# Dense projection with merged weights, gated experts and label-chosen low-rank adapters

A Trainium2 kernel in raw Bass, and a series of changes to it. Each change is traced through the code, then its result is given.

The kernel first merges dense and low-rank weights into a matrix kept as a rounded part `p_hi` and a remainder `p_lo`, over 16 steps. It then runs 64 steps `q`, eight for each of eight batches, in which the Tensor engine sums `x_hi` times both parts and `x_lo` times `p_hi` into the PSUM banks `cols`. Beside this the Scalar and Vector engines quantise the input group by group from `xq`, compute router gates and copy finished tiles to `ost`, at slots set by tables such as `GROUPS`, `OUT` and `TAKE`. SP loads `xs` and stores the output, and Pool, for batches 1 to 7, loads `xq`, fills `x_hi` and completes `x_lo` by DMA. Each engine runs its own stream, and counted semaphores order the streams.

## The inputs

The reference program's inputs, by name, type and shape:

~~~text
x: float32 [8, 256, 1024]
condB_thresholds: float32 [8]
condB_deltas: float32 [8]
condB_zeropoints: float32 [8]
itok_B_0_2: int32 [8]
L0_ffn_router_w: float32 [4, 1024]
L0_ffn_A: float32 [4, 16, 1024]
L0_ffn_B: float32 [4, 1024, 16]
L1_cond_W: float32 [1024, 1024]
L1_cond_lora_A: float32 [5, 1024, 32]
L1_cond_lora_B_w: float32 [1024, 32]
L1_ffn_gate: float32 [8, 16]
L1_ffn_kernel: float32 [1024, 1024]
L1_ffn_bias: float32 [1024]
L1_ffn_lora_A: float32 [16, 32, 1024]
L1_ffn_lora_B: float32 [16, 1024, 32]
L1_ffn_lora_A_shared: float32 [32, 1024]
L1_ffn_lora_B_shared: float32 [1024, 32]
~~~

## The kernel

This version passes the check below. Parts that the changes do not touch are left out, as marked.

~~~python
import numpy as np
import concourse.bass as bass
from concourse import mybir
F32 = mybir.dt.float32
F32R = mybir.dt.float32r
I16 = mybir.dt.int16
I32 = mybir.dt.int32
U8 = mybir.dt.uint8
ALU = mybir.AluOpType
ACT = mybir.ActivationFunctionType
AX = mybir.AxisListType.X
P = 128
BATCH = 8
TOK = 256
TT = TOK // P
D = 1024
KT = D // P
G = 8
E, R0 = 4, 16
ER = E * R0
RT = ER + E
R = 32
NL = 16
RG = P // NL
NG = R // RG
LAB = 5
HALF = D // 2
HALVES = 2
STEPS = HALVES * KT
BG = P // R
LEVELS = 63.0
TOP_K = 2.0
ZSLOTS = 4
KPARTS = 4
WARM, WARMUPS = 256, 7
LORA0 = 4.0
LORA1 = 0.5
def build(nc, a, out_t, itok):
    arena = [(nc.sbuf_base + 31) // 32 * 32]
    def place(name, shape, dt, at=None, after=0):
        size = int(np.prod(shape[1:])) * mybir.dt.size(dt)
        size = (size + 31) // 32 * 32
        if at is None:
            at = arena[0]
            arena[0] += size
        t = nc.alloc_sbuf_tensor_at(name, shape, dt, offset=at + after)
        return t[:], at
# ... lines 48 to 115 left out
    t_dram = nc.dram_tensor("t_dram", (R, BATCH, D), F32).ap()
    u_dram = nc.dram_tensor("u_dram", (BATCH, P, KT, R), F32).ap()
    bank = [nc.alloc_psum_tensor(f"bank{i}", [P, HALF], F32)[:] for i in range(8)]
# ... lines 119 to 137 left out
    ab_hi_made, ab_lo_made = sem("ab_hi_made"), sem("ab_lo_made")
    xs_in, z_read = sem("xs_in"), sem("z_read")
    u_stored = [sem("u_stored0"), sem("u_stored1")]
    ub_in = [sem("ub_in0"), sem("ub_in1")]
# ... lines 142 to 150 left out
    vfull, v_lo_made, v_made, v_copied = sem("vfull"), sem("v_lo_made"), sem("v_made"), sem("v_copied")
    bwp_padded, bwp_hi_made, bwp_made = sem("bwp_padded"), sem("bwp_hi_made"), sem("bwp_made")
    t_made = sem("t_made")
    kfull, k_sum, kp_hi_made, kp_lo_made = sem("kfull"), sem("k_sum"), sem("kp_hi_made"), sem("kp_lo_made")
    w_hi_made, w_lo_made = sem("w_hi_made"), sem("w_lo_made")
    ufull, u_made = sem("ufull"), sem("u_made")
    ofull, p_hi_made, ofree = sem("ofull"), sem("p_hi_made"), sem("ofree")
    abs_made, levels_made, raised = sem("abs_made"), sem("levels_made"), sem("raised")
    valued, begun, masked, merged = sem("valued"), sem("begun"), sem("masked"), sem("merged")
    mid_made, gate_step, gap_made, exp_made = sem("mid_made"), sem("gate_step"), sem("gap_made"), sem("exp_made")
    gates_made = sem("gates_made")
    mg_made, mgt_full, mgt_made = sem("mg_made"), sem("mgt_full"), sem("mgt_made")
    x_hi_made, x_lo_made, x_hi_in, x_neg_made, x_lo_in = (
        sem(n) for n in ("x_hi_made", "x_lo_made", "x_hi_in", "x_neg_made", "x_lo_in"))
    bet_hi_made, bet_lo_made, bpfull, bp_made = sem("bet_hi_made"), sem("bet_lo_made"), sem("bpfull"), sem("bp_made")
    bp_lo_made, bp_copied = sem("bp_lo_made"), sem("bp_copied")
    mg_zeroed = sem("mg_zeroed")
    bufull, bu_made = sem("bufull"), sem("bu_made")
    zfull, zt_made = sem("zfull"), sem("zt_made")
    XPARTS = 2
    XK = KT // XPARTS
    RING = len(obank)
    CRING = len(cols)
    TILES = TT * HALVES
    AHEAD = 2
    LAGS = [(2, 4, 5, 6, 7, 9), (2, 3, 3, 4, 4, 5), (3, 4, 4, 5, 6, 8), (3, 6, 6, 7, 8, 10), (2, 5, 5, 6, 8, 9), (2, 3, 3, 3, 4, 5), (1, 2, 2, 4, 4, 5), (2, 2, 3, 3, 4, 6)]
    TAKEN = [0, 1, 0, 2, 2, 2, 1, 1, 1, 1, 1, 1, 1, 1, 1, 1, 1, 2]
    ORDER = [(c, g) for c in range(BATCH) for g in range(G)]
    SLOTS = STEPS + BATCH * KT
    LAST = STEPS + BATCH * KT - 8
    rest, room = len(ORDER) - AHEAD - sum(TAKEN), LAST + 1 - len(TAKEN)
    TAKEN += [(i + 1) * rest // room - i * rest // room for i in range(room)]
    TAKEN += [0] * (SLOTS - len(TAKEN))
    starts = [AHEAD + sum(TAKEN[:i]) for i in range(SLOTS + 1)]
    GROUPS = [ORDER[starts[i]:starts[i + 1]] for i in range(SLOTS)] + [[]]
    DONE = [max([-1] + [i for i in range(SLOTS) if (c, G - 1) in GROUPS[i]]) for c in range(BATCH)]
    MID, RANK, EXP, GATE, TURN, OUT = {}, {}, {}, {}, {}, {}
    for c, d in enumerate(DONE):
        mid_at, rank_at, exp_at, gate_at, turn_at, out_at = LAGS[c]
        MID[d + mid_at], RANK[d + rank_at], EXP[d + exp_at], GATE[d + gate_at], TURN[d + turn_at] = c, c, c, c, c
        OUT[d + out_at if c < ZSLOTS else max(d + out_at, STEPS + (c - ZSLOTS + 1) * KT)] = c
    OUT = {c: at for at, c in OUT.items()}
    OUT_AT = OUT
    OUT = {at: c for c, at in OUT_AT.items()}
    XAT, ZAT = (2, 4), 4
    V_AT = (4, 10)
    AB_PARTS = [(0, slice(0, D)), (1, slice(0, HALF)), (1, slice(HALF, D))]
    LOADS = STEPS - 2
    TLAG = 3
    def step_of(m):
        return m if m < KT else m + 2
    def load_of(n):
        return n if n < KT else 2 * KT - 1 - n if n < KT + 2 else n - 2
    def tile_of(n):
        return n if n < KT else STEPS - 1 - n
    def side(n):
        return n % 2 if n < KT else (n + 1) % 2
    def former(m):
        return {KT: KT - 1, KT + 1: KT - 2}.get(m, m - 2)
    ZEND = [max(b * KT - 1, OUT_AT[b] - STEPS, 1) for b in range(BATCH)]
    CLOSE = [max(b * KT + 1, ZEND[b] + 1) for b in range(BATCH)]
    LAG = 3
    TAKE = [max(2 * q + 1, CLOSE[q // TILES]) + LAG for q in range(BATCH * TILES)]
    def slot(b, j):
        return STEPS + b * KT + j
    HOMES = [[0, 1, 2, 3]]
    for c in range(1, BATCH):
        first, second, third, fourth = HOMES[-1]
        HOMES.append([third, fourth, second, first])
    def acc(c):
        return HOMES[c][0]
    def turn(c, g):
        return HOMES[c][0 if g == 0 else 1 + (g - 1) % 3]
    def group(g):
        return slice(G - 1 - g, G - g)
    x_v, w_v, k_v = a["xt"], a["w"], a["k"]
    KO = KT // KPARTS
    with nc.allow_non_contiguous_dma(reason="rows of 1 KB and small constants"), nc.Block() as block:
        @block.gpsimd
        def _(pool):
            def quant_input(c):
                if c == 1:
                    pool.wait_ge(w_in[0], 16 * 2)
                if c >= 2:
                    pool.wait_ge(levels_made, (c - 1) * G)
                    pool.wait_ge(abs_made, c - 1)
                pool.dma_start(xq[:, c % 2], x_v[c]).then_inc(xq_in[c % 2], 16)
            def x_split(c):
                if c == 1:
                    pool.wait_ge(ofull, STEPS)
                else:
                    pool.wait_ge(x_done, c - 1)
                pool.dma_start(x_hi[:, c % 2], x_v[c]).then_inc(x_hi_in, 16)
                for p in range(XPARTS):
                    part = slice(p * XK, (p + 1) * XK)
                    pool.wait_ge(x_neg_made, (c - 1) * XPARTS + p + 1)
                    pool.dma_start(x_lo[:, c % 2, part], x_v[c][:, part], accum_op=ALU.add).then_inc(x_lo_in, 16)
            for c in range(1, 4):
                quant_input(c)
            for c in range(1, BATCH):
                x_split(c)
                if c + 3 < BATCH:
                    quant_input(c + 3)
        @block.sync
        def _(sp):
            sp.dma_start(small, a["small"]).then_inc(small_in, 16)
            sp.dma_start(itok_sb, itok).then_inc(itok_in, 16)
            for g in range(NG):
                sp.dma_start(la[:, g], a["la"][:, g]).then_inc(lora_in[g], 16)
            sp.dma_start(bw, a["bw"]).then_inc(bw_in, 16)
            sp.dma_start(ab_raw, a["ab"]).then_inc(ab_in, 16)
            sp.dma_start(wst[0], w_v[0]).then_inc(w_in[0], 16)
            for i in range(KPARTS):
                sp.dma_start(kst[:, i * KO:(i + 1) * KO], k_v[0, :, i * KO:(i + 1) * KO]).then_inc(k_part_in[i], 16)
            sp.dma_start(ident_raw, a["ident"]).then_inc(ident_in, 16)
            sp.dma_start(bdmask, a["bdmask"]).then_inc(bdmask_in, 16)
            sp.dma_start(xq[:, 0], x_v[0]).then_inc(x_first_in, 16)
            sp.dma_start(wst[1], w_v[1]).then_inc(w_in[1], 16)
            sp.wait_ge(itok_in, 16)
# ... lines 270 to 277 left out
            def table_rows(g):
                sp.wait_ge(t_made, HALVES * (g + 1))
                at = g // 2 * 2 * R
                sp.dma_start(t_dram[g * RG:(g + 1) * RG].rearrange("r b d -> (r b) d"), tst[at:at + 2 * R, g % 2]).then_inc(t_stored[g], 16)
            def adapters(b):
                s = b % 2
                sp.dma_start(ub[:, s, :, 0:R], u_dram[b]).then_inc(ub_in[s], 16)
                sp.dma_start(ub[:, s, :, R:2 * R], a["al"][bass.ds(label[b], 1)].rearrange("o p k r -> p (o k) r")).then_inc(ub_in[s], 16)
            def rows(b):
                sp.dma_start(tb[0:R, b % 2], t_dram[:, b]).then_inc(tb_in[b % 2], 16)
            def u_store(i):
                sp.wait_ge(u_made, i + 1)
                sp.dma_start(u_dram[:, :, i].rearrange("b p r -> p b r"), ust[:, i % 2].rearrange("p (b r) -> p b r", b=BATCH)).then_inc(u_stored[i % 2], 16)
# ... lines 291 to 311 left out
            for s in range(2):
                sp.wait_ge(u_stored[s], 16 * KT // 2)
            sp.wait_ge(w_hi_made, LOADS - 1)
            sp.wait_ge(w_lo_made, LOADS - 1)
            sp.dma_start(bet, a["bet"]).then_inc(bet_in, 16)
            sp.wait_ge(w_hi_made, LOADS)
            sp.wait_ge(w_lo_made, LOADS)
            for b in range(2):
                adapters(b)
            sp.wait_ge(ofull, STEPS)
            sp.dma_start(xs, x_v[0]).then_inc(xs_in, 16)
            def xs_load(b):
                sp.wait_ge(x_lo_made, XPARTS)
                sp.wait_ge(z_read, b)
                sp.dma_start(xs, x_v[b]).then_inc(xs_in, 16)
                if b + 1 < BATCH:
                    adapters(b + 1)
            xs_load(1)
            for b in range(BATCH):
                if b + 2 < BATCH:
                    xs_load(b + 2)
                for t in range(TT):
                    if b + 1 < BATCH:
                        sp.wait_ge(taken, b * TILES + (t + 1) * HALVES)
                        sp.dma_start(out_t[b, t], ost[:, t]).then_inc(out_stored[t], 16)
                    else:
                        for h in range(HALVES):
                            at = slice(h * HALF, (h + 1) * HALF)
                            sp.wait_ge(taken, b * TILES + t * HALVES + h + 1)
                            sp.dma_start(out_t[b, t, :, at], ost[:, t, at]).then_inc(out_stored[t], 16)
                if b + 2 < BATCH:
                    sp.wait_ge(ofull, STEPS + (b + 1) * TILES)
                    rows(b + 2)
            for t in range(TT):
                sp.wait_ge(out_stored[t], 16 * (BATCH - 1 + HALVES))
        @block.scalar
        def _(act):
            def magnitude(c):
                if c:
                    act.wait_ge(masked, c * (G - 1))
                nc.scalar.activation(absx, xq[:, c % 2], ACT.Abs).then_inc(abs_made, 1)
            def levels(c, g):
                if g == 0 and c == 0:
                    act.wait_ge(x_first_in, 16)
                elif g == 0:
                    act.wait_ge(xq_in[c % 2], 16 * ((c + 1) // 2))
                if c * G + g >= 2:
                    act.wait_ge(raised, c * G + g - 1)
                nc.scalar.activation(level[:, g % 2], xq[:, c % 2], ACT.Copy, scale=inv[:, group(g)]).then_inc(levels_made, 1)
            def raise_levels(c, g):
                act.wait_ge(levels_made, c * G + g + 1)
                if g == 3 and c == 0:
                    act.wait_ge(ab_lo_made, len(AB_PARTS))
                if g == 3 and c:
                    act.wait_ge(mid_made, c)
                elif g >= 4:
                    act.wait_ge(merged, c * (G - 1) + g - 3)
                elif c and g < 3:
                    act.wait_ge(merged, c * (G - 1) + g - 2)
                nc.scalar.activation(val[:, turn(c, g)], level[:, g % 2], ACT.Relu, bias=shift[:, group(g)],
                                     scale=par[:, 1, group(g)]).then_inc(raised, 1)
            def quant(c, g):
                if g + 1 < G:
                    levels(c, g + 1)
                elif c + 1 < BATCH:
                    levels(c + 1, 0)
                raise_levels(c, g)
                if c and g == 0:
                    magnitude(c)
            def weight_hi(m):
                n = step_of(m)
                act.wait_ge(w_in[side(n)], 16 * (m // 2 + 1))
                if n >= 2:
                    act.wait_ge(ofull, n - 1)
                nc.scalar.activation(w_hi[side(n)], wst[side(n)], ACT.Copy).then_inc(w_hi_made, 1)
            def kp_split(h):
                for o in range(KT):
                    act.wait_ge(k_sum, h * KT + o + 1)
                    if h == 1 and o < KT - 1:
                        act.wait_ge(kp_read, o + 1)
                    elif h == 1:
                        act.wait_ge(ofull, KT)
                    if h == 1:
                        act.wait_ge(vfull, 1)
                    nc.scalar.activation(kp_hi[:, o], kst[:, o], ACT.Copy).then_inc(kp_hi_made, 1)
            def v_lo_rows(h):
                act.wait_ge(vfull, h + 1)
                for g in range(2):
                    act.wait_ge(t_stored[g], 16)
                nc.scalar.activation(tb[R:2 * R, 0, h * HALF:(h + 1) * HALF], vbank[h][0:R], ACT.Copy, scale=LORA1).then_inc(v_lo_made, 1)
            def v_copy():
                act.wait_ge(v_made, HALVES)
                nc.scalar.activation(tb[R:2 * R, 1], tb[R:2 * R, 0], ACT.Copy).then_inc(v_copied, 1)
            def bwp_hi():
                act.wait_ge(bw_in, 16)
                nc.scalar.activation(bwp_k[:, :, R:2 * R], bw[:, :, 0:R], ACT.Copy).then_inc(bwp_hi_made, 1)
            def gate_exp(c):
                act.wait_ge(gap_made, c + 1)
                nc.scalar.activation(expo, gap, ACT.Exp).then_inc(exp_made, 1)
            def gated_out(c):
                act.wait_ge(mgt_full, c + 1)
                if c >= ZSLOTS:
                    act.wait_ge(ofull, STEPS + (c - ZSLOTS + 1) * TILES)
                nc.scalar.activation(zt[2 * R:P, c % ZSLOTS], mgbank[ER:2 * ER, 0:TOK], ACT.Copy).then_inc(mgt_made, 1)
            def x_part(p):
                act.wait_ge(xs_in, 16)
                act.wait_ge(ofull, STEPS)
                part = slice(p * XK, (p + 1) * XK)
                nc.scalar.activation(x_hi[:, 0, part], xs[:, part], ACT.Copy).then_inc(x_hi_made, 1)
            def x_neg(c, p):
                act.wait_ge(x_hi_in, 16 * c)
                part = slice(p * XK, (p + 1) * XK)
                nc.scalar.activation(x_lo[:, c % 2, part], x_hi[:, c % 2, part].bitcast(F32), ACT.Copy, scale=-1.0).then_inc(x_neg_made, 1)
            def bu_out(c):
                act.wait_ge(bufull, c + 1)
                if c >= 2:
                    act.wait_ge(zfull, c - 1)
                nc.scalar.activation(bu[2 * R:P, c % 2], zbank[ER:2 * ER, TOK:TOK + 2 * R], ACT.Copy).then_inc(bu_made, 1)
            def bp_lo_out():
                for h in range(HALVES):
                    act.wait_ge(bpfull, h + 1)
                    for g in range(2, NG):
                        act.wait_ge(t_stored[g], 16)
                    nc.scalar.activation(tb[2 * R:P, 0, h * HALF:(h + 1) * HALF], sbank[h][0:ER], ACT.Copy).then_inc(bp_lo_made, 1)
            def bp_copy():
                act.wait_ge(bp_made, HALVES)
                nc.scalar.activation(tb[2 * R:P, 1], tb[2 * R:P, 0], ACT.Copy).then_inc(bp_copied, 1)
            def bias_hi():
                act.wait_ge(bias_in, 16)
                nc.scalar.activation(bias, bias_raw, ACT.Copy).then_inc(bias_hi_made, 1)
            def out_tile(n):
                c, (t, h) = n // TILES, divmod(n % TILES, HALVES)
                act.wait_ge(ofull, STEPS + n + 1)
                if c:
                    act.wait_ge(out_stored[t], 16 * c)
                nc.scalar.activation(ost[:, t, h * HALF:(h + 1) * HALF], cols[n % CRING], ACT.Copy).then_inc(taken, 1)
            def rows_out(n):
                g, h = divmod(n, HALVES)
                act.wait_ge(tfull, n + 1)
                at = g // 2 * 2 * R
                nc.scalar.activation(tst[at:at + 2 * R, g % 2, h * HALF:(h + 1) * HALF], tbank[g % 2][h * 2 * R:(h + 1) * 2 * R],
                                     ACT.Copy).then_inc(t_made, 1)
            for m in range(KT // 4):
                act.wait_ge(afull, m + 1)
# ... lines 456 to 461 left out
            for part in AB_PARTS:
                nc.scalar.activation(ab[(slice(None),) + part], ab_raw[(slice(None),) + part], ACT.Copy).then_inc(ab_hi_made, 1)
            weight_hi(0)
            kp_split(0)
            bwp_hi()
            act.wait_ge(ident_in, 16)
            nc.scalar.activation(ident, ident_raw, ACT.Copy).then_inc(ident_made, 1)
            def u_out(n):
                act.wait_ge(ufull, n + 1)
                if n >= 2:
                    act.wait_ge(u_stored[n % 2], 16 * (n // 2))
                nc.scalar.activation(ust[:, n % 2], ubank[n], ACT.Copy).then_inc(u_made, 1)
            act.wait_ge(tables, 1)
            def p_out(n):
                act.wait_ge(ofull, n + 1)
                h, i = n // KT, tile_of(n)
                nc.scalar.activation(p_hi[:, h, i], obank[n % RING], ACT.Copy).then_inc(p_hi_made, 1)
            levels(0, 0)
            raise_levels(0, 0)
# ... lines 481 to 492 left out
            for n in range(STEPS):
# ... lines 494 to 504 left out
                if n - 1 in V_AT:
                    v_lo_rows(V_AT.index(n - 1))
                if n - 3 == V_AT[1]:
                    v_copy()
                if n == STEPS - 1:
                    act.wait_ge(ofull, STEPS - 1)
                    act.wait_ge(bet_in, 16)
                    nc.scalar.activation(betp, bet, ACT.Copy).then_inc(bet_hi_made, 1)
                if n in OUT:
                    gated_out(OUT[n])
                if n == STEPS - 2:
                    bias_hi()
                if n == 0:
                    for c, g in GROUPS[0]:
                        quant(c, g)
                if 1 < n < KT - 1:
                    u_out(n)
                for c, g in GROUPS[n + 1]:
                    quant(c, g)
                if n in EXP:
                    gate_exp(EXP[n])
            p_out(STEPS - 1)
            for p in range(XPARTS):
                x_part(p)
            for c, g in GROUPS[STEPS + 1]:
                quant(c, g)
            bp_lo_out()
            bu_out(0)
            for q in range(BATCH * KT + LAG + 1):
                b, j = divmod(q, KT)
                if q - 1 in ZEND:
                    z = ZEND.index(q - 1)
                    act.wait_ge(zfull, z + 1)
                    if z >= ZSLOTS:
                        act.wait_ge(ofull, STEPS + (z - ZSLOTS + 1) * TILES)
                    nc.scalar.activation(zt[0:2 * R, z % ZSLOTS], zbank[0:2 * R, 0:TOK], ACT.Copy).then_inc(zt_made, 1)
                if q == 2:
                    bp_copy()
                for n in range(BATCH * TILES):
                    if TAKE[n] == q:
                        out_tile(n)
                if slot(b, j) in OUT:
                    gated_out(OUT[slot(b, j)])
                if 0 < q < BATCH * KT:
                    for c, g in GROUPS[slot(b, j) + 1]:
                        quant(c, g)
                if slot(b, j) in EXP:
                    gate_exp(EXP[slot(b, j)])
                if b + 1 < BATCH and j in XAT:
                    x_neg(b + 1, XAT.index(j))
                if b + 1 < BATCH and j == ZAT:
                    bu_out(b + 1)
            for n in range(BATCH * TILES):
                if TAKE[n] > BATCH * KT + LAG:
                    out_tile(n)
        @block.vector
        def _(dve):
            def value(c, g):
                dve.wait_ge(raised, c * G + g + 1)
                v = val[:, turn(c, g)]
                nc.vector.tensor_scalar(v, v, width[:, group(g)], unshift[:, group(g)], ALU.min, ALU.add).then_inc(valued, 1)
            def mask(c, g):
                if g == 1:
                    if c:
                        dve.wait_ge(merged, c * (G - 1))
                elif g >= 3:
                    dve.wait_ge(merged, c * (G - 1) + g - 2)
                nc.vector.tensor_scalar(inside[:, g % 2], absx, thr[:, group(g)], None, ALU.is_gt).then_inc(masked, 1)
            def merge(c, g):
                dve.wait_ge(valued, c * G + g + 1)
                dve.wait_ge(masked, c * (G - 1) + g)
                if g == 1:
                    dve.wait_ge(begun, c + 1)
                else:
                    dve.wait_ge(merged, c * (G - 1) + g - 1)
                nc.vector.copy_predicated(val[:, acc(c)], inside[:, g % 2], val[:, turn(c, g)]).then_inc(merged, 1)
            def begin(c):
                dve.wait_ge(valued, c * G + 1)
                dve.wait_ge(abs_made, c + 1)
                nc.vector.scalar_tensor_tensor(val[:, acc(c)], absx, thr[:, group(0)], val[:, acc(c)],
                                               ALU.is_gt, ALU.mult).then_inc(begun, 1)
            def quant(c, g):
                value(c, g)
                if g == 0:
                    begin(c)
                if g + 1 < G:
                    mask(c, g + 1)
                if g:
                    merge(c, g)
            def weight_lo(m):
                n = step_of(m)
                dve.wait_ge(w_hi_made, m + 1)
                if n >= 2:
                    dve.wait_ge(ofull, n - 1)
                nc.vector.tensor_tensor(w_lo[side(n)], wst[side(n)], w_hi[side(n)].bitcast(F32), ALU.subtract).then_inc(w_lo_made, 1)
            def v_add(h):
                dve.wait_ge(v_lo_made, h + 1)
                row = tb[R:2 * R, 0, h * HALF:(h + 1) * HALF]
                nc.vector.scalar_tensor_tensor(row, vbank[h][R:2 * R], LORA1, row, ALU.mult, ALU.add).then_inc(v_made, 1)
            def bp_add(h):
                dve.wait_ge(bp_lo_made, h + 1)
                at = slice(h * HALF, (h + 1) * HALF)
                nc.vector.tensor_tensor(tb[2 * R:P, 0, at], sbank[h][ER:2 * ER], tb[2 * R:P, 0, at], ALU.add).then_inc(bp_made, 1)
            def k_add(h, o):
                if h:
                    dve.wait_ge(k2_in, 16)
                else:
                    dve.wait_ge(k_part_in[o // KO], 16)
                dve.wait_ge(kfull, h * KT + o + 1)
                nc.vector.tensor_tensor(kst[:, o], kbank[h][o], kst[:, o], ALU.add).then_inc(k_sum, 1)
            def kp_lo_part(h):
                if h:
                    dve.wait_ge(vfull, 1)
                for o in range(KT):
                    dve.wait_ge(kp_hi_made, h * KT + o + 1)
                    nc.vector.tensor_tensor(kp_lo[:, o], kst[:, o], kp_hi[:, o].bitcast(F32), ALU.subtract).then_inc(kp_lo_made, 1)
# ... lines 621 to 633 left out
            GATE_STEPS = 10
            def then(ins, n):
                ins.then_inc(gate_step, 1)
                dve.wait_ge(gate_step, n)
            def order(c):
# ... lines 639 to 654 left out
                dve.wait_ge(gate_step, n + 5)
                nc.vector.tensor_tensor(beats, beats, ties, ALU.add).then_inc(gate_step, 1)
                dve.wait_ge(gate_step, n + 6)
                nc.vector.reduce_sum(rank, beats, AX).then_inc(gate_step, 1)
            def gate(c):
                n = c * GATE_STEPS
                mid = midbank[:, 0:TT * RT].rearrange("p (t m) -> p t m", t=TT)
                dve.wait_ge(exp_made, c + 1)
                dve.wait_ge(gate_step, n + 7)
                then(nc.vector.scalar_tensor_tensor(gates, rank, TOP_K, expo, ALU.is_lt, ALU.mult), n + 8)
                then(nc.vector.reduce_sum(total, gates, AX), n + 9)
                then(nc.vector.reciprocal(total, total), n + 10)
                nc.vector.scalar_tensor_tensor(gates, gates, LORA0, total.unsqueeze(2).to_broadcast([P, TT, E]),
                                               ALU.mult, ALU.mult).then_inc(gates_made, 1)
                dve.wait_ge(gates_made, c + 1)
                nc.vector.tensor_tensor(mg[:, :, ER:2 * ER].rearrange("p t (e r) -> p t e r", e=E), mid[:, :, 0:ER].rearrange("p t (e r) -> p t e r", e=E),
                                        gates.unsqueeze(3).to_broadcast([P, TT, E, R0]), ALU.mult).then_inc(mg_made, 1)
            def x_part(p):
                dve.wait_ge(x_hi_made, p + 1)
                part = slice(p * XK, (p + 1) * XK)
                nc.vector.tensor_tensor(x_lo[:, 0, part], xs[:, part], x_hi[:, 0, part].bitcast(F32),
                                        ALU.subtract).then_inc(x_lo_made, 1)
            for m in range(KT // 4, KT // 2):
                dve.wait_ge(afull, m + 1)
                for i in range(2):
                    last = nc.vector.tensor_copy(
                        aefft[:, 2 * m + i].rearrange("p (b g r) -> p b g r", b=BATCH, g=NG),
                        obank[m][:, i * BATCH * R:(i + 1) * BATCH * R].rearrange("p (g r b) -> p b g r", g=NG, b=BATCH))
                last.then_inc(afree_late, 1)
            def ab_lo(n):
                dve.wait_ge(ab_hi_made, n + 1)
                at = (slice(2 * R, 3 * R) if n else slice(R, 2 * R),) + AB_PARTS[n]
                nc.vector.tensor_tensor(ab[at], ab_raw[at], ab[at].bitcast(F32), ALU.subtract).then_inc(ab_lo_made, 1)
            ab_lo(0)
# ... lines 689 to 706 left out
            def ranks(k):
                if k in RANK:
                    order(RANK[k])
                if k in GATE:
                    gate(GATE[k])
            def p_out(n):
                dve.wait_ge(p_hi_made, n + 1)
                h, i = n // KT, tile_of(n)
                if n < KT:
                    dve.wait_ge(tfull, n // HALVES * HALVES + HALVES)
                nc.vector.tensor_tensor(p_lo[:, h, i], obank[n % RING], p_hi[:, h, i].bitcast(F32), ALU.subtract).then_inc(ofree, 1)
            for n in range(STEPS):
                if 1 < n < KT:
                    k_add(1, n - 2)
                if n == KT:
                    k_add(1, KT - 1)
                    kp_lo_part(1)
                if n and n + 1 < STEPS and n + 1 not in (KT, KT + 1):
                    weight_lo(load_of(n + 1))
                if n:
                    p_out(n - 1)
                if n - 1 in V_AT:
                    v_add(V_AT.index(n - 1))
                if n == STEPS - 1:
                    dve.wait_ge(bet_hi_made, 1)
                    nc.vector.tensor_tensor(betp[:, :, 0:ER], bet[:, :, 0:ER], betp[:, :, ER:2 * ER].bitcast(F32), ALU.subtract).then_inc(bet_lo_made, 1)
                if n == KT - 1:
                    k_add(1, n - 1)
                for c, g in GROUPS[n]:
                    quant(c, g)
                ranks(n)
            p_out(STEPS - 1)
            for p in range(XPARTS):
                x_part(p)
            dve.wait_ge(bias_hi_made, 1)
            nc.vector.tensor_tensor(bias[R:2 * R], bias_raw[R:2 * R], bias[R:2 * R].bitcast(F32),
                                    ALU.subtract).then_inc(bias_made, 1)
            for b in range(BATCH):
                for j in range(KT):
                    ranks(slot(b, j))
                    for c, g in GROUPS[slot(b, j)]:
                        quant(c, g)
                    if b == 0 and j == 0:
                        for h in range(HALVES):
                            bp_add(h)
        @block.tensor
        def _(pe):
            mm = nc.tensor.matmul
            gm = gmix.rearrange("p r b -> p (r b)")
            def keep_warm(n):
                for _ in range(n):
                    mm(obank[3][:, 0:WARM], warm[:, 0:P], warm, start=True, stop=True)
            pe.wait_ge(warm_made, 1)
            keep_warm(WARMUPS)
            pe.wait_ge(gmix_made, 1)
            def k_update(h, o):
                if h == 0 and o >= len(kfirst):
                    pe.wait_ge(k_sum, o - len(kfirst) + 1)
                elif h and o == 0:
                    pe.wait_ge(ab_lo_made, len(AB_PARTS))
                    pe.wait_ge(k_sum, KT)
                elif h and o == KT - 1:
                    pe.wait_ge(k_sum, KT + o - 1)
                elif h and o < KT - 2:
                    pe.wait_ge(k_sum, KT + o)
                elif h:
                    pe.wait_ge(t_made, HALVES * NG)
                mm(kbank[h][o], ab[:, 0, o * P:(o + 1) * P], ab[:, 1, h * HALF:(h + 1) * HALF],
                   start=True, stop=True).then_inc(kfull, 1)
            def v_product(h):
                pe.wait_ge(bwp_padded, 1)
                pe.wait_ge(t_made, NG * HALVES)
                pe.wait_ge(bwp_made, 1)
                pe.wait_ge(kp_lo_made, (h + 1) * KT)
                for o in range(KT):
                    mm(vbank[h][0:3 * R], bwp[:, 2 * R * o:2 * R * o + 3 * R], kp_hi[:, o], start=o == 0, stop=False)
                    last = mm(vbank[h][0:3 * R], bwp[:, 2 * R * o:2 * R * o + 3 * R], kp_lo[:, o], start=False, stop=o == KT - 1)
                last.then_inc(vfull, 1)
# ... lines 785 to 799 left out
            def u_product(n):
                pe.wait_ge(w_in[n % 2], 16 * (n // 2 + 1))
                if n >= 2:
                    pe.wait_ge(u_made, n)
                for o in range(KT):
                    if n == 0 and o == 2:
                        pe.wait_ge(ab_lo_made, 2)
                        for k in range(len(kfirst)):
                            k_update(0, k)
                    mm(ubank[n], wst[n % 2][:, o], aefft[:, o], start=o == 0, stop=False)
            def u_adapters(n):
                pe.wait_ge(alt_in, 16 * BATCH)
                pe.wait_ge(cbd_made, 1)
                for q in range(BATCH // BG):
                    last = mm(ubank[n][:, q * P:(q + 1) * P], alt[:, q, n * P:(n + 1) * P], cbd[:, q],
                              start=False, stop=q == BATCH // BG - 1)
                last.then_inc(ufull, 1)
            def table_product(n):
                g, h = divmod(n, HALVES)
                pe.wait_ge(lb_in[g], 16)
                if g == 0:
                    pe.wait_ge(cbd_made, 1)
                elif g == 1:
                    pe.wait_ge(k_sum, KT)
                else:
                    pe.wait_ge(t_made, HALVES * (g - 1))
                mm(tbank[g % 2][h * 2 * R:(h + 1) * 2 * R], gm, lb[:, g, h * HALF:(h + 1) * HALF], start=True, stop=True).then_inc(tfull, 1)
            def mid(c):
                pe.wait_ge(merged, (c + 1) * (G - 1))
                pe.wait_ge(ra_in, 16)
                if c:
                    pe.wait_ge(mgt_made, c)
                else:
                    pe.wait_ge(v_made, 1)
                for t in range(TT):
                    for k in range(KT):
                        last = mm(midbank[:, t * RT:(t + 1) * RT], val[:, acc(c), k, t * P:(t + 1) * P], ra[:, k],
                                  start=k == 0, stop=k == KT - 1)
                last.then_inc(mid_made, 1)
            def gated_turn(c):
                pe.wait_ge(mg_made, c + 1)
                if c == 0:
                    pe.wait_ge(mg_zeroed, 1)
                for t in range(TT):
                    last = mm(mgbank[:, t * P:(t + 1) * P], mg[:, t], ident.bitcast(F32), start=True, stop=True)
                last.then_inc(mgt_full, 1)
            def z_begin(c):
# ... lines 847 to 856 left out
                last.then_inc(bufull, 1)
                pe.wait_ge(xs_in, 16 * (c + 1))
                for k in range(KT):
                    last = mm(zbank[0:2 * R, 0:TOK], ub[:, t, k], xs[:, k], start=k == 0, stop=False)
                last.then_inc(z_read, 1)
            def z_end(c):
                pe.wait_ge(bu_made, c + 1)
                pe.wait_ge(mgt_made, c + 1)
                mm(zbank[0:2 * R, 0:TOK], bu[2 * R:P, c % 2], zt[2 * R:P, c % ZSLOTS], start=False, stop=True).then_inc(zfull, 1)
            for n in range(STEPS):
# ... lines 867 to 881 left out
                for o in range(KT):
# ... lines 883 to 892 left out
                    if n == KT - 1 and o == KT - 2:
                        k_update(1, n)
                last.then_inc(ofull, 1)
                if n == 0:
                    u_adapters(0)
# ... lines 898 to 905 left out
                if n in V_AT:
                    v_product(V_AT.index(n))
                if n in MID and h:
                    mid(MID[n])
                if n in TURN:
# ... lines 911 to 917 left out
                    mm(sbank[h], betp[:, k], p_hi[:, h, k], start=o == 0, stop=False)
                    last = mm(sbank[h], betp[:, k], p_lo[:, h, k], start=False, stop=o == KT - 1)
                last.then_inc(bpfull, 1)
            z_begin(0)
            def close(n):
                c, (t, h) = n // TILES, divmod(n % TILES, HALVES)
                mm(cols[n % CRING], zt[:, c % ZSLOTS, t * P:(t + 1) * P], tb[:, c % 2, h * HALF:(h + 1) * HALF],
                   start=False, stop=True).then_inc(ofull, 1)
            for q in range(BATCH * KT):
                b, j = divmod(q, KT)
                n, part = divmod(q, 2)
                s, (t, h) = b % 2, divmod(n % TILES, HALVES)
                if q == 0:
                    pe.wait_ge(x_lo_made, XPARTS)
                elif j == 0:
                    pe.wait_ge(x_hi_in, 16 * b)
                    pe.wait_ge(x_lo_in, 16 * b * XPARTS)
                if part == 0:
                    if n < RING:
                        pe.wait_ge(ofree, STEPS)
                    elif n < CRING:
                        pe.wait_ge(bp_made, HALVES)
                    else:
                        pe.wait_ge(taken, n - CRING + 1)
                o, at = cols[n % CRING], slice(t * P, (t + 1) * P)
                if part == 0:
                    if n == 0:
                        pe.wait_ge(ones_made, 1)
                        pe.wait_ge(bias_made, 1)
                    mm(o, ones, bias[:, h * HALF:(h + 1) * HALF], start=True, stop=False)
                for k in range(part * KT // 2, (part + 1) * KT // 2):
                    mm(o, x_hi[:, s, k, at], p_hi[:, h, k], start=False, stop=False)
                    mm(o, x_hi[:, s, k, at], p_lo[:, h, k], start=False, stop=False)
                    last = mm(o, x_lo[:, s, k, at], p_hi[:, h, k], start=False, stop=False)
                if j == KT - 1:
                    last.then_inc(x_done, 1)
                if q in ZEND:
                    z_end(ZEND.index(q))
                if q in CLOSE:
                    c = CLOSE.index(q)
                    pe.wait_ge(zt_made, c + 1)
                    pe.wait_ge(tb_in[c % 2], 16 * (c // 2 + 1))
# ... lines 960 to 974 left out
def kernel(**inputs):
# ... lines 976 to 981 left out
    arrays = {
        "xt": c(v["x"].reshape(BATCH, TOK, KT, P).transpose(0, 3, 2, 1)),
        "small": c(np.concatenate([
            np.broadcast_to(np.concatenate([v["condB_thresholds"], v["condB_deltas"], v["condB_zeropoints"]]), (P, 3 * G)),
            np.tile(v["L1_ffn_gate"].T, (RG, 1)), (i16[:, None] // NL == np.arange(RG)[None, :]).astype(np.float32)], axis=1)),
        "ra": c(np.concatenate([v["L0_ffn_A"].reshape(ER, D), v["L0_ffn_router_w"]]).reshape(RT, KT, P).transpose(2, 1, 0)),
        "bet": c(np.tile(v["L0_ffn_B"].reshape(E, KT, P, R0).transpose(2, 1, 0, 3).reshape(P, KT, ER), (1, 1, 2))),
        "w": c(v["L1_cond_W"].reshape(KT, P, KT, P).transpose(2, 1, 0, 3)),
        "k": c(v["L1_ffn_kernel"].reshape(KT, P, HALVES, HALF).transpose(2, 1, 0, 3)),
        "ab": c(np.tile(np.stack([v["L1_ffn_lora_A_shared"], v["L1_ffn_lora_B_shared"].T], 1), (3, 1, 1))),
        "la": c(v["L1_ffn_lora_A"].transpose(1, 0, 2).reshape(NG, P, D).transpose(1, 0, 2)),
        "lb": c(v["L1_ffn_lora_B"].transpose(2, 0, 1).reshape(NG, P, D).transpose(1, 0, 2)),
        "bw": c(np.tile(v["L1_cond_lora_B_w"].reshape(KT, P, R).transpose(1, 0, 2), (1, 1, BG))),
# ... lines 995 to 1003 left out
    aps = {k: nc.dram_tensor(f"{k}_in", x.shape, mybir.dt.from_np(x.dtype), kind="ExternalInput").ap() for k, x in arrays.items()}
    out_t = nc.dram_tensor("out_t", (BATCH, TT, P, D), F32, kind="ExternalOutput").ap()
# ... lines 1006 to 1010 left out
~~~

## The check

Each version is built for the chip and then run in the instruction-level simulator with its race detector on. The run must end, and the outputs must be finite and agree with the reference within bounds. A version can fail by a data race (a PSUM bank conflict among them), a semaphore race, a deadlock, NaN or inf, wrong values, a read of memory that it has not written, or a refusal by the build. The simulator fills memory that was never written with NaN and refuses most reads of bytes that still belong to an earlier tile.

## Change 1, to the kernel above

~~~diff
--- before.py
+++ after.py
@@ -160,8 +160,9 @@
     mid_made, gate_step, gap_made, exp_made = sem("mid_made"), sem("gate_step"), sem("gap_made"), sem("exp_made")
     gates_made = sem("gates_made")
     mg_made, mgt_full, mgt_made = sem("mg_made"), sem("mgt_full"), sem("mgt_made")
-    x_hi_made, x_lo_made, x_hi_in, x_neg_made, x_lo_in = (
-        sem(n) for n in ("x_hi_made", "x_lo_made", "x_hi_in", "x_neg_made", "x_lo_in"))
+    x_hi_made, x_lo_made, x_neg_made = (
+        sem(n) for n in ("x_hi_made", "x_lo_made", "x_neg_made"))
+    x_lo_in = [sem("x_lo_in0"), sem("x_lo_in1")]
     bet_hi_made, bet_lo_made, bpfull, bp_made = sem("bet_hi_made"), sem("bet_lo_made"), sem("bpfull"), sem("bp_made")
     bp_lo_made, bp_copied = sem("bp_lo_made"), sem("bp_copied")
     mg_zeroed = sem("mg_zeroed")
@@ -192,7 +193,7 @@
     OUT = {c: at for at, c in OUT.items()}
     OUT_AT = OUT
     OUT = {at: c for c, at in OUT_AT.items()}
-    XAT, ZAT = (2, 4), 4
+    XAT, ZAT = (1, 3), 4
     V_AT = (4, 10)
     AB_PARTS = [(0, slice(0, D)), (1, slice(0, HALF)), (1, slice(HALF, D))]
     LOADS = STEPS - 2
@@ -236,15 +237,10 @@
                     pool.wait_ge(abs_made, c - 1)
                 pool.dma_start(xq[:, c % 2], x_v[c]).then_inc(xq_in[c % 2], 16)
             def x_split(c):
-                if c == 1:
-                    pool.wait_ge(ofull, STEPS)
-                else:
-                    pool.wait_ge(x_done, c - 1)
-                pool.dma_start(x_hi[:, c % 2], x_v[c]).then_inc(x_hi_in, 16)
                 for p in range(XPARTS):
                     part = slice(p * XK, (p + 1) * XK)
                     pool.wait_ge(x_neg_made, (c - 1) * XPARTS + p + 1)
-                    pool.dma_start(x_lo[:, c % 2, part], x_v[c][:, part], accum_op=ALU.add).then_inc(x_lo_in, 16)
+                    pool.dma_start(x_lo[:, c % 2, part], x_v[c][:, part], accum_op=ALU.add).then_inc(x_lo_in[c % 2], 16)
             for c in range(1, 4):
                 quant_input(c)
             for c in range(1, BATCH):
@@ -322,6 +318,7 @@
             sp.dma_start(xs, x_v[0]).then_inc(xs_in, 16)
             def xs_load(b):
                 sp.wait_ge(x_lo_made, XPARTS)
+                sp.wait_ge(x_hi_made, b * XPARTS)
                 sp.wait_ge(z_read, b)
                 sp.dma_start(xs, x_v[b]).then_inc(xs_in, 16)
                 if b + 1 < BATCH:
@@ -419,8 +416,14 @@
                 part = slice(p * XK, (p + 1) * XK)
                 nc.scalar.activation(x_hi[:, 0, part], xs[:, part], ACT.Copy).then_inc(x_hi_made, 1)
             def x_neg(c, p):
-                act.wait_ge(x_hi_in, 16 * c)
+                act.wait_ge(xs_in, 16 * (c + 1))
+                if c == 1:
+                    act.wait_ge(ofull, STEPS)
+                else:
+                    act.wait_ge(x_done, c - 1)
                 part = slice(p * XK, (p + 1) * XK)
+                nc.scalar.activation(x_hi[:, c % 2, part], xs[:, part], ACT.Copy).then_inc(x_hi_made, 1)
+                act.wait_ge(x_hi_made, c * XPARTS + p + 1)
                 nc.scalar.activation(x_lo[:, c % 2, part], x_hi[:, c % 2, part].bitcast(F32), ACT.Copy, scale=-1.0).then_inc(x_neg_made, 1)
             def bu_out(c):
                 act.wait_ge(bufull, c + 1)
@@ -930,8 +933,7 @@
                 if q == 0:
                     pe.wait_ge(x_lo_made, XPARTS)
                 elif j == 0:
-                    pe.wait_ge(x_hi_in, 16 * b)
-                    pe.wait_ge(x_lo_in, 16 * b * XPARTS)
+                    pe.wait_ge(x_lo_in[b % 2], 16 * XPARTS * ((b + 1) // 2))
                 if part == 0:
                     if n < RING:
                         pe.wait_ge(ofree, STEPS)
~~~

The change has `x_neg` copy `x_hi` from `xs` in place of a DMA, and splits `x_lo_in` by batch parity. Two things are to be checked: whether the matmuls' wait on `x_lo_in[b % 2]` covers every write of that batch's `x_hi` and `x_lo`, and whether the waits of `x_neg`, `xs_load` and the Pool queue holding `x_split` and `quant_input` form no cycle.

Each batch from 1 to 7 adds 2 × 16 to `x_lo_in[c % 2]`, and the matmuls wait for 32 in batches 1 and 2, 64 in 3 and 4, 96 in 5 and 6, 128 in 7. Batch b + 2 adds nothing early, since its `x_neg` waits for `x_done` of batch b. Each accumulating DMA follows `x_neg_made` for its part, and that negation follows the part's `x_hi_made`. The full count covers both tensors.

`x_neg(c, 0)`, at q = 8c - 7, waits for `xs_in` and `x_done` (for c = 1, `ofull` in place of `x_done`). `xs_load(c)` needs `x_hi_made` at 2c, from earlier batches' copies, and `z_read` at c; the Scalar engine's earlier `bu_out(c - 1)` has already seen `bufull` from `z_begin(c - 1)`, whose one later wait is for the load that batch c - 1's copies already used. For c of 3 and more, SP's earlier stores need tiles up to 4c - 9, taken at q = 8c - 14.

`x_done` at c - 1 needs `x_split` only up to c - 2, behind `quant_input(c)`, whose levels end in `quant(c - 2, 6)`, long issued. Behind `x_split(c)` stands `quant_input(c + 3)`, first needed in `quant(c + 2, 7)`: `ORDER` entry 31 for c = 1, while `x_neg(1, 1)` follows entry 23; 55 against 41 for c = 4. No circle closes.

Verdict: it passes the check.

Result: the version passed the check.

## Change 2, to the kernel above

~~~diff
--- before.py
+++ after.py
@@ -321,7 +321,7 @@
             sp.wait_ge(ofull, STEPS)
             sp.dma_start(xs, x_v[0]).then_inc(xs_in, 16)
             def xs_load(b):
-                sp.wait_ge(x_lo_made, XPARTS)
+                sp.wait_ge(x_lo_made, b * XPARTS)
                 sp.wait_ge(z_read, b)
                 sp.dma_start(xs, x_v[b]).then_inc(xs_in, 16)
                 if b + 1 < BATCH:
~~~

The change makes the wait on `x_lo_made` in `xs_load` grow with the batch, from `XPARTS` to `b * XPARTS`. Two things are to be checked: whether `x_lo_made` is incremented often enough to reach `b * XPARTS` for every `b` passed to `xs_load`, and whether the `z_read` wait keeps each refill of `xs` behind the last matmul that reads the previous batch.

Only the Vector engine's `x_part` adds to `x_lo_made`, and it is called only for batch 0, in one loop `for p in range(XPARTS):`, so the semaphore ends at 2. For batches 1 to 7 the Pool DMAs that finish `x_lo` add to `x_lo_in`. `xs_load(1)` asks for 2 and passes. At b = 0 the SP loop calls `xs_load(b + 2)`, which asks for 4, and no instruction adds the missing 2.

`z_begin` adds one `z_read` at its last matmul on `xs`, so that wait does guard the previous batch; in `xs_load(2)` it is never reached.

SP stops ahead of the stores of batch 0. `xs_in` stays at 32 while `z_begin(2)` waits for 48, which stops the Tensor engine. `TAKE[4]` is 12: at q = 12 `out_tile(4)` needs `out_stored[0]` at 16, from a store behind SP's wait. `x_neg(2, 1)` comes later at that q, so `x_neg_made` cannot pass 3, and `x_split(2)` on Pool waits for 4. Nothing can release SP, and the run never ends.

Verdict: it deadlocks.

Result: the version deadlocked.

~~~text
DeadlockException: Deadlock detected!
simulate(): machine quiescent with 45 timeline(s) still parked — deadlock:
  core 0 I-138: parked on SemWait { wait: SyncWait { sync_type: semaphore, id: 199, ant_name: Some("x_neg_made"), wait_mode: sem_ge_imm, wait_value: Some(4), wait_reg: None }, receive_overhead_ns: 8 }
  core 0 I-1751: parked on SemWait { wait: SyncWait { sync_type: semaphore, id: 183, ant_name: Some("raised"), wait_mode: sem_ge_imm, wait_value: Some(31), wait_reg: None }, receive_overhead_ns: 7 }
  core 0 I-1753: parked on DeviceAcquire { device: Engine { engine: DVE, component: WAIT_STAGE }, role: OTHER, parts: DeviceParts { mask: 65535, mode: 0 } }
  core 0 I-1756: parked on DeviceAcquire { device: Engine { engine: DVE, component: WAIT_STAGE }, role: OTHER, parts: DeviceParts { mask: 65535, mode: 0 } }
[cut]
~~~

## Change 3, to the kernel above

~~~diff
--- before.py
+++ after.py
@@ -192,7 +192,7 @@
     OUT = {c: at for at, c in OUT.items()}
     OUT_AT = OUT
     OUT = {at: c for c, at in OUT_AT.items()}
-    XAT, ZAT = (2, 4), 4
+    XAT, ZAT = (1, 3), 4
     V_AT = (4, 10)
     AB_PARTS = [(0, slice(0, D)), (1, slice(0, HALF)), (1, slice(HALF, D))]
     LOADS = STEPS - 2
~~~

The change moves the two `x_neg` calls of each batch one slot earlier in the Scalar engine's stream, from `XAT` of `(2, 4)` to `(1, 3)`. Two things are to be checked: whether the earlier wait on `x_hi_in` holds back no `out_tile`, `quant` or `zt` copy that `x_done` depends on, and whether `x_neg` writes an `x_lo` slot only after the matmuls of batch `c - 2` have read it.

`x_neg(b + 1, 0)` now precedes the Scalar work of q = 8b + 2, and for b of 1 and more its `x_hi_in` needs `x_done` at b, from Tensor step 8b - 1. The `out_tile` with `TAKE` 8b + 2 is tile 4b - 1; `pe.wait_ge(taken, n - CRING + 1)` asks for it only at a later tile. The `zt` copies there follow `z_end` at steps 25 and 41, after step 8b - 1; `gated_out(4)` serves `z_end(4)` at step 34, after 31. For b = 0 `x_split(1)` waits for `ofull` instead. `MID` lies at least one slot after the batch's last group in `GROUPS`, which the Scalar engine issues a slot early.

Pool's tightest demand is `quant_input(7)` ahead of `x_split(5)`: `levels_made` at 48, ending in `quant(5, 6)`, `ORDER` entry 46. `starts[51]` is 47, so `GROUPS[50]` issues it just ahead of `x_neg(5, 0)`. The second `x_neg` finds its count already met.

For c of 2 and more `x_split(c)` issues its `x_hi` DMA after `pool.wait_ge(x_done, c - 1)`, counted by the last matmul of batch c - 2. Only c such DMAs precede `x_neg(c, 0)`, so `x_hi_in` at 16c implies that count, and `x_lo` is written after its readers.

Verdict: it passes the check.

Result: the version passed the check.
